# A change to a kernel

A Trainium2 kernel in raw Bass. Each change is traced through the code before it is run; then its result is given, and at the end why.

## The inputs

From the reference program:

~~~python
kernel_name = 'mk_gnn_preln_d4_gnn_r16_f1f02d'
~~~

The reference program's inputs, by name, type and shape:

~~~text
x: float32 [6250, 128]
src: int32 [100000]
dst: int32 [100000]
edge_attr_128: float32 [100000, 128]
edge_type_2: int32 [100000]
edge_type_200: int32 [100000]
L0_gnn_W1: float32 [128, 128]
L0_gnn_W2: float32 [128, 128]
L0_gnn_W3: float32 [128, 128]
L0_gnn_re_attention_weight: float32 [200]
L0_gnn_u: float32 [384]
L0_gnn_en_weight: float32 [128, 128]
L0_gnn_re_weight: float32 [128, 128]
L0_gnn_re_specific_attention: float32 [128]
L1_gnn_W: float32 [128, 128]
L1_gnn_att_src: float32 [8, 16]
L1_gnn_att_dst: float32 [8, 16]
L1_gnn_bias: float32 [128]
L2_gnn_w_self_W: float32 [128, 128]
L2_gnn_w_self_b: float32 [128]
L2_gnn_w_nei_W: float32 [128, 128]
L2_gnn_w_edge_W: float32 [128, 128]
L3_gnn_W_data: float32 [128, 128]
L3_gnn_b_data: float32 [128]
L3_gnn_W_control: float32 [128, 128]
L3_gnn_b_control: float32 [128]
L3_gnn_W_self: float32 [128, 128]
L3_gnn_b_self: float32 [128]
~~~

## The kernel

This version passes the check below. Parts that the changes do not touch are left out, as marked.

~~~python
from contextlib import ExitStack
import concourse.bass as bass
from concourse import mybir
ALU = mybir.AluOpType
ACT = mybir.ActivationFunctionType
F32 = mybir.dt.float32
BF16 = mybir.dt.bfloat16
I32 = mybir.dt.int32
AX_X = mybir.AxisListType.X
RADD = bass.bass_isa.ReduceOp.add
N = 6250
D = 128
E = 100000
NREL = 200
EP, EC = 125, 800
CUT = 96
NT = 49
NP = NT * 128
NW = 25
WN = 256
NT0 = E // 128 + NW
ND = 49
WD = 128
NTL = 830
NTB = 7
BIG = 1.0e30
PAD = 256 << 21
LAST = E - 128
SC_BRANCH, SC_FIRST = 88, 128
GS = 11
BANKS, ADD_LAG = (0, 1, 2, 3, 6, 7), 8
NG = -(-NT0 // GS)
NL1 = 832
NC1 = NL1 // 16
LAG0 = GS + 11
SLOTS = 36
SLOTS0, LATE0, LATE1 = 36, 8, 4
ACT_NORMS = (2, 3)
LAG1 = 36
class Count:
    def __init__(self, sem):
        self.sem, self.n, self.at = sem, 0, {}
    def one(self, name=None):
        self.n += 1
        if name is not None:
            self.at[name] = self.n
        return 1
def program(nc, x, src, dst, edge_attr_128, edge_type_2, edge_type_200,
# ... lines 49 to 53 left out
    with ctx:
        def sb(name, shape, dt=F32):
            return ctx.enter_context(nc.sbuf_tensor(name, shape, dt))
        def sem(name):
            return ctx.enter_context(nc.semaphore(name))
        def dram(name, shape, dt=F32):
            return nc.dram_tensor(name, shape, dt).ap()
        WTAB = sb("WTAB", [64, NTB * 128], I32)
        XS = sb("XS", [128, NT, D])
        HN = sb("HN", [128, NT, 144])
        RA = sb("RA", [128, 6528])
        RB = sb("RB", [128, NW * 292])
        RC = sb("RC", [128, 6528])
        RING = sb("RING", [128, 34, 145])
        WTAB0, WTAB1 = WTAB[0:1, :], WTAB[32:33, :]
        GR = RING[:, :, :].rearrange("p a b -> p (a b)")
        IDX0 = sb("IDX0", [128, NTB * 128], I32)
        KEY0 = sb("KEY0", [128, NTB * 128])
# ... lines 72 to 76 left out
        OH = sb("OH", [128, 4, WN])
        OHB = sb("OHB", [128, 4, WN], BF16)
        OHT = sb("OHT", [128, 4, WN], BF16)
        IOTA = sb("IOTA", [128, WN])
        IOTAB = sb("IOTAB", [128, WN], BF16)
        IOI = sb("IOI", [128, WN], I32)
        IDENT = sb("IDENT", [128, 128])
        IDENTB = sb("IDENTB", [128, 128], BF16)
        TRI = sb("TRI", [128, 128])
        ONES = sb("ONES", [128, 128])
        BD = sb("BD", [128, 8])
        WT = sb("WT", [128, 12, 128])
        RHS1 = sb("RHS1", [128, 144])
        ADC = sb("ADC", [128, 16])
        COLS = sb("COLS", [128, 16])
        RELB = sb("RELB", [128, NREL])
        BIAS1 = sb("BIAS1", [128, D])
        ROWS = sb("ROWS", [1, 512])
        AD3 = sb("AD3", [128, 50, 24], BF16)
        ST = sb("ST", [128, 640])
        SI = sb("SI", [128, 64], I32)
        RDEG = sb("RDEG", [128, NT])
        CUM0 = sb("CUM0", [128, NW])
        TWI = sb("TWI", [128, 16], I32)
        PS = [ctx.enter_context(nc.psum_tensor(f"PS{i}", [128, 512], F32)) for i in range(8)]
        TAB = [dram(f"TAB{i}", (NP, D)) for i in range(3)]
        TABQ = dram("TABQ", (NP, 132))
        TABG = dram("TABG", (NP, 136))
# ... lines 105 to 108 left out
        RECX = dram("RECX", (E // 16 + 1, 128), I32)
        RECA = dram("RECA", (E, 2), I32)
        RECB = dram("RECB", (E, 2), I32)
        EA = dram("EA", (E, D))
        TW0 = dram("TW0", (NTB, 128), I32)
        TW1 = dram("TW1", (NTB, 128), I32)
        TBT = dram("TBT", (NTB, 128), I32)
        KFD = dram("KFD", (128, NTB * 128))
        I3D = dram("I3D", (128, NTB * 128), I32)
        ATTD = dram("ATTD", (128, NW * WN))
# ... lines 119 to 139 left out
        s_oh, s_mm, s_ad = sem("onehots"), sem("summed"), sem("added")
        nrm = [Count(sem(f"norm{i}")) for i in range(4)]
        s_root, s_tr, s_te, s_rel = sem("roots"), sem("transposed"), sem("evacuated"), sem("relu_rows")
        s_tab = [sem(f"tab{i}_put") for i in range(3)]
        s_tabq, s_tabg, s_tabn = sem("tabq_put"), sem("tabg_put"), sem("tabn_put")
        s_tabm = [sem(f"tabm_put{i}") for i in range(2)]
        s_rec0 = sem("rec0_rows")
        s_wsel = sem("weights_v")
        misc, s_misc_t = Count(sem("misc_v")), sem("misc_t")
        s_hn_t, s_hn, s_acc_t, s_acc, s_tq = sem("rows_t"), sem("rows_tanh"), sem("cols_t"), sem("cols_tanh"), sem("q_col")
        s_pb_t, s_pb = sem("pb_t"), sem("pb")
        s_score, soft = sem("scores"), Count(sem("soft_v"))
        s_got, s_gmax, s_gmax_t, s_gm2, s_gm2_t, s_gm3 = (sem("group_got"), sem("group_max"), sem("group_max_t"), sem("group_max2"),
                                                          sem("group_max2_t"), sem("group_run"))
        s_fac, s_shift, s_exp = sem("group_fac"), sem("group_shift"), sem("group_exp")
        s_ohb, s_oh0, s_mm0, s_ad0 = sem("att_onehot"), sem("att_weighted"), sem("att_summed"), sem("att_added")
        fin0, s_end_a, s_fin_p = Count(sem("att_end_v")), sem("ends_a"), sem("att_end_p")
        s_x1_t, s_x1, s_hw_t, s_hw = sem("x1_t"), sem("x1_v"), sem("hw_t"), sem("hw")
        pre1 = Count(sem("gat_prep_v"))
        s_klast, s_kfl = sem("key_ends_t"), sem("key_firsts")
        s_ob, s_tp, s_oc, s_lk, s_ox, s_gx, s_mb, s_ab = (sem("g_onehot"), sem("g_turned"), sem("g_turned_sb"), sem("g_look"),
                                                          sem("g_onehot32"), sem("g_weighted"), sem("g_summed"), sem("g_added"))
        chain, s_ct, s_ca, s_scaled = Count(sem("chain_v")), sem("chain_t"), sem("chain_a"), sem("g_rescaled")
        s_scw = sem("g_rescaled_rows")
        s_bias = sem("bias")
        s_nr = [sem(f"normed{i}") for i in range(4)]
        post = Count(sem("post_v"))
        s_wtr_t, s_wtr = sem("wtr_t"), sem("wtr")
        s_attl, s_own_t, own = sem("att_load"), sem("own_t"), Count(sem("own_v"))
        s_n3_t, s_n3, s_t3_t, s_t3 = sem("nei_t"), Count(sem("nei_v")), sem("tab3_t"), sem("tab3_a")
        s_brow, s_bs, s_i3l, s_self_t, s_self = sem("b_rows"), sem("b_self"), sem("i3_load"), sem("self_t"), sem("self_a")
        s_out_t, s_out_v, s_out = sem("out_t"), sem("out_v"), sem("out_put")
        def edges(ap):
            return ap.rearrange("(p c) -> p c", c=EC)
        def slot(k, dt=I32):
            v = RA[0:EP, k * EC:(k + 1) * EC]
            return v if dt is F32 else v.bitcast(dt)
        def slotb(k, dt=I32):
            v = RC[0:EP, k * EC:(k + 1) * EC]
            return v if dt is F32 else v.bitcast(dt)
        work2 = RING[:, 0:6, :].rearrange("p a b -> p (a b)")[:, 0:EC]
        ringf = RING[:, 6:34, :].rearrange("p a b -> p (a b)")
        def rs(k):
            return ringf[0:EP, k * EC:(k + 1) * EC]
        posi0, v0, v1 = slotb(4), slotb(5), slot(4)
        FLG = SI[:, 41:42]
        FIRST = RB[0:EP, 0:NW * CUT]
        BUFS = [RECA, RECB]
        EID = rs(4).bitcast(I32)
        VP = RB[0:EP, 0:2 * EC].bitcast(I32).rearrange("p (c k) -> p c k", k=2)
        GKI, GPI = rs(3).bitcast(I32), RB[0:EP, 4 * EC:5 * EC].bitcast(I32)
        GROWS = RB[0:EP, 5 * EC:5 * EC + 16 * 128].rearrange("p (a d) -> p a d", d=128)
        tf = ST[:, 320:327]
        cnt1 = ST[:, 384:384 + ND]
        RR = RC[:, 0:NTB * 128].rearrange("p (b l) -> p b l", l=128)
        RRI = RR.bitcast(I32)
        RL = RC[:, NTB * 128:NTB * 128 + 128].bitcast(I32)
        RLF = RC[:, NTB * 128 + 128:NTB * 128 + 256]
        HNF = HN[:, :, :].rearrange("p a b -> p (a b)")
        KR = [HNF[:, k * 896:(k + 1) * 896].rearrange("p (b l) -> p b l", l=128) for k in range(5)]
        DI1 = HNF[:, 5 * 896:6 * 896].bitcast(I32).rearrange("p (b l) -> p b l", l=128)
        GD = GR[:, 0:SLOTS * 128].rearrange("p (a d) -> p a d", d=128)
        ATT = RB[:, 0:NW * WN]
        ACC = RA[:, 0:NW * WN]
        HF = HN[:, :, 0:128]
# ... lines 205 to 207 left out
        TYP, KEYA = SC1, SC1
# ... lines 209 to 211 left out
        PB = RB[:, 0:NW * WN]
# ... lines 213 to 216 left out
        S0, QE = SC1, SC2
        MG, FG, ZG = ST[:, 0:80], ST[:, 80:160], ST[:, 160:240]
        GM, SW = ST[:, 240:320], ST[:, 320:352]
        MR = ST[0:1, 352:356]
        junk = RC[:, 0:2 * WN].rearrange("p (a b) -> p a b", b=WN)
        STARTS, SEENBY, SHARES = RC[:, 896:896 + NG], RC[:, 1024:1024 + NW * NG], RC[:, 2944:2944 + NW * NG]
        RG0 = GR[:, 0:SLOTS0 * 132].rearrange("p (a d) -> p a d", d=132)
        MX = MG[:, NG - 1:NG]
        AR = ST[:, 0:NT * 8].rearrange("p (t h) -> p t h", h=8)
        AF = RC[:, 0:NT * 8].rearrange("p (t h) -> p t h", h=8)
        OBR = RA[:, 0:52 * 64].bitcast(BF16).rearrange("p (a b) -> p a b", b=WD)
        OHQ = OH[:, :, :].rearrange("p a b -> p (a b)").rearrange("p (a b) -> p a b", b=WD)
        OHTQ = OHT[:, :, :].rearrange("p a b -> p (a b)").rearrange("p (a b) -> p a b", b=WD)
        AC1 = RB[:, :].rearrange("p (n f) -> p n f", f=146)
        GRP = [g.rearrange("p (a f) -> p a f", f=146) for g in (GR[:, 0:2336], GR[:, 2336:4672], RC[:, 4192:6528])]
        ECH = [RC[:, 0:128], RC[:, 128:256]]
        K8, KT = RC[:, 256:384], RC[:, 384:512]
        BN = RC[:, 512:640]
        FW, FV, RV, RW = (RC[:, 640 + 128 * k:768 + 128 * k] for k in range(4))
        AEC, DCH = RC[:, 1152:1280], RC[:, 1280:1408]
        NER, NBR, NBB, KLR = RC[0:1, 1408:2240], RC[0:1, 2240:3072], RC[0:1, 3072:3904], WE0[0:1, 0:NL1]
        TR17, V17 = ST[0:1, 0:136], ST[0:1, 136:272]
        F17 = [ST[0:1, 272:408], ST[0:1, 408:544]]
        CFR = RC[0:1, 3904:4032]
        TRB, VBR = WE0[0:1, 384:512], WE0[0:1, 640:768]
        FBR, CBR = WE0[0:1, 0:128], WE0[0:1, 128:256]
        OHR, OHN = WE0[0:1, 256:384], WE0[0:1, 512:640]
        R18, DR = ST[0:1, 544:562], ST[0:1, 562:570]
        F18 = ST[:, 576:594]
        KFR = SC2[0:1, 0:NL1]
        SN = [SC1[:, 0:392], SC1[:, 400:792], SC2[:, 0:392], SC2[:, 400:792], RC[:, 1024:1416], WE0[:, 0:392], WE0[:, 400:792]]
        n8 = [s.rearrange("p (t h) -> p t h", h=8) for s in SN]
        CT, CT2 = WE0[:, 800:849], RC[:, 1416:1416 + NT]
        SUMS, DEN, SM, DEG = AC1[:, 0:NT, 0:128], AC1[:, 0:NT, 128:136], AC1[:, 0:NT, 136:144], AC1[:, 0:NT, 144]
        S4 = SUMS.rearrange("p t (h c) -> p t h c", c=16)
        H4 = HN[:, :, 0:128].rearrange("p t (h c) -> p t h c", c=16)
        SELF = HN[:, :, 136:144]
        WTR = [RC[:, k * 128:(k + 1) * 128] for k in range(6)]
        HT = RA[:, 0:NP]
        AG = RB[:, 0:NW * WN]
        ATC = HNF[:, 0:NW * WN]
        NM = ATC[:, 0:NP].rearrange("p (t d) -> p t d", d=128)
        T3v = TAB3.rearrange("(t p k) d -> p t (k d)", p=128, k=2)
        STAGE = [RC[:, 768 + 2048 * k:768 + 2048 * (k + 1)].rearrange("p (a b) -> p a b", b=256) for k in range(2)]
        BROW = RC[:, 4864:5120]
        bs, mv, sd, rd = (ST[:, 0:6 * NT], ST[:, 6 * NT:8 * NT], ST[:, 8 * NT:9 * NT], ST[:, 9 * NT:10 * NT])
        mvv = mv.rearrange("p (t k) -> p t k", k=2)
        NB = [ST[:, 490:490 + NT], RC[:, 450:450 + NT], ST[:, 490:490 + NT], ST[:, 490:490 + NT]]
        def span8(g):
            return 8 * g, min(8 * g + 8, NT)
        def fours(k0, k1):
            return [(a, min(a + 4, k1)) for a in range(k0, k1, 4)]
        def v8(ap):
            return ap.rearrange("p (g h) -> p g h", h=8)
        def rows_of(t):
            return GRP[(t // 16) % 3][:, t % 16, :]
        def group_of(g):
            return slice(g * GS, min(g * GS + GS, NT0))
        def landed(e, k, t):
            q = t // 4
            if k == ATTR:
                e.wait_ge(s_land[q % 8], 16 * counted(q, 8, NTL))
            else:
                e.wait_ge(s_ring[q % 16], 16 * (seen[k][q % 16] + counted(q, 16, ROW_PASSES[k])))
        def counted(q, n_sems, n):
            return 4 * (q // n_sems) + min(4, n - 4 * q)
        ATTR, SUM0, SCORES, GAT, MEAN, TYPED = 0, 1, 4, 5, 6, 7
        ROW_PASSES = (NTL, NT0, NT0, NT0, NT0, NL1, NTL, NTL)
# ... lines 285 to 287 left out
        before, fours_before = {}, {}
# ... lines 289 to 291 left out
        def one_hot(t, wide):
            if wide:
                return OHW12[:, t % 12, :]
            return OHN8[:, t % 12, :] if t % 12 < 8 else OHN4[:, t % 12 - 8, :]
        def sums_of(t, wide):
            if wide:
                return PS[BANKS[t % 12 // 2]][:, t % 2 * WN:t % 2 * WN + WN]
            return PS[BANKS[t % 12 // 4]][:, t % 4 * WD:t % 4 * WD + WD]
        def att_one_hot(t):
            return OH[:, t % 4, :] if t % 8 < 4 else OH4[:, t % 4, :]
        def att_sums(t):
            return PS[t % 12 // 2][:, t % 2 * WN:t % 2 * WN + WN]
        def gat_sums(t):
            return PS[t % 6 // 2][:, t % 2 * 146:t % 2 * 146 + 146]
        used = []
        def window(e, regs, tab, t, n=NW):
            if t % 16 == 0:
                for r in regs:
                    e.free_register(r)
                used.append(t)
                regs[:] = [e.alloc_register(f"w_{len(used)}_{i}") for i in range(16)]
                e.load(regs, tab[0:1, t:t + 16], bass_reorder=False)
            return e.snap(regs[t % 16], donate=True, min_val=0, max_val=n - 1)
        block = ctx.enter_context(nc.Block())
        @block.vector
        def _(v):
            def own_done(c):
                if c.n:
                    v.wait_ge(c.sem, c.n)
# ... lines 321 to 383 left out
            def pack():
                v.tensor_scalar(v0, slot(0), 255, 21, ALU.bitwise_and, ALU.logical_shift_left).then_inc(prep.sem, prep.one())
                v.wait_ge(s_dst, 16)
                own_done(prep)
                v.tensor_scalar(wi, slot(1), 8, None, ALU.logical_shift_left).then_inc(prep.sem, prep.one())
                own_done(prep)
                v.tensor_tensor(v0, v0, wi, ALU.bitwise_or).then_inc(prep.sem, prep.one())
                v.wait_ge(s_types, 32)
                own_done(prep)
                v.tensor_tensor(v0, v0, slot(2), ALU.bitwise_or).then_inc(prep.sem, prep.one("v0"))
# ... lines 394 to 442 left out
            def windows(cum, wout):
                v.memset(wout, 0.0).then_inc(prep.sem, prep.one())
                for b in range(1, NW):
                    v.wait_ge(prep.sem, prep.n)
                    v.scalar_tensor_tensor(out=wout, in0=tf, scalar=cum[:, b - 1:b], in1=wout, op0=ALU.is_ge,
                                           op1=ALU.add).then_inc(prep.sem, prep.one())
                v.wait_ge(prep.sem, prep.n)
# ... lines 450 to 501 left out
            def decode(di, dst_f, srci, sh, mask):
                if mask is None:
                    v.tensor_scalar(di, srci, sh, None, ALU.arith_shift_right).then_inc(prep.sem, prep.one())
                else:
                    v.tensor_scalar(di, srci, sh, mask, ALU.arith_shift_right, ALU.bitwise_and).then_inc(prep.sem, prep.one())
                v.wait_ge(prep.sem, prep.n)
                v.tensor_copy(dst_f, di).then_inc(prep.sem, prep.one())
                v.wait_ge(prep.sem, prep.n)
# ... lines 510 to 513 left out
            KA = KR[3]
# ... lines 515 to 538 left out
            def columns(dst_t, banks, turn):
                for half, (a, b) in enumerate(((0, 4), (4, NTB))):
                    v.wait_ge(s_col_t, turn + half + 1)
                    v.tensor_copy(dst_t[:, a * 128:b * 128], PS[banks[half]][:, 0:(b - a) * 128]).then_inc(cols.sem, cols.one())
# ... lines 543 to 548 left out
            def wsel(t):
                if t >= 2:
                    v.wait_ge(s_wsel, t - 1)
                v.scalar_tensor_tensor(out=wsel_s[:, (t % 2) * NREL:(t % 2 + 1) * NREL], in0=IOTA[:, 0:NREL],
                                       scalar=TYP[:, t:t + 1], in1=RELB[:, :], op0=ALU.is_equal, op1=ALU.mult,
                                       accum_out=WE0[:, t:t + 1]).then_inc(s_wsel, 1)
            def own_term(t):
                if t % 16 != 1 or not 1 <= t // 16 <= NT:
                    return
                k = t // 16 - 1
                v.wait_ge(s_own_t, k + 1)
                v.tensor_scalar(NM[:, k, :], PS[4][:, 0:128], RDEG[:, k:k + 1], None, ALU.mult).then_inc(own.sem, own.one())
                v.wait_ge(own.sem, own.n)
                v.tensor_tensor(NM[:, k, :], NM[:, k, :], PS[5][:, 0:128], ALU.add).then_inc(own.sem, own.one())
            def sum_pass(i, acc, tab, key, weighted=False, choose=False, own_terms=False):
                n, base, base4 = ROW_PASSES[i], before[i], fours_before[i]
                width, blocks = (WN, NW) if weighted else (WD, ND)
                for t in range(n + ADD_LAG):
# ... lines 567 to 584 left out
                    if t >= ADD_LAG:
# ... lines 586 to 591 left out
                        sl = acc[:, bass.ds(w * width, width)]
                        v.tensor_tensor(sl, sl, sums_of(k, weighted), ALU.add).then_inc(s_ad, 1)
                v.wait_ge(s_ad, base + n)
            v.memset(ATT, 0.0).then_inc(misc.sem, misc.one())
# ... lines 596 to 599 left out
            def stats(i, g):
                c, (k0, k1) = nrm[i], span8(g)
                own_done(c)
                for t in range(k0, k1):
                    v.bn_stats(bs[:, 6 * t:6 * t + 6], XS[:, t, :]).then_inc(c.sem, c.one())
                v.wait_ge(c.sem, c.n)
                for t in range(k0, k1):
                    v.bn_aggr(mv[:, 2 * t:2 * t + 2], bs[:, 6 * t:6 * t + 6]).then_inc(c.sem, c.one())
                v.wait_ge(c.sem, c.n)
                v.tensor_scalar(sd[:, k0:k1], mvv[:, k0:k1, 1], 1.0e-5, None, ALU.add).then_inc(c.sem, c.one(("sd", g)))
            def scale(i, g):
                c, (k0, k1) = nrm[i], span8(g)
                v.wait_ge(s_root, 7 * i + g + 1)
                v.reciprocal(rd[:, k0:k1], sd[:, k0:k1]).then_inc(c.sem, c.one())
                v.wait_ge(c.sem, c.n)
                for t in range(k0, k1):
                    v.tensor_scalar(HN[:, t, 0:128], XS[:, t, :], mvv[:, t, 0:1], rd[:, t:t + 1], ALU.subtract,
                                    ALU.mult).then_inc(c.sem, c.one(("hn", t)))
            def factors(i, g):
                c, (k0, k1) = nrm[i], span8(g)
                v.wait_ge(s_root, 7 * i + g + 1)
                v.reciprocal(rd[:, k0:k1], sd[:, k0:k1]).then_inc(c.sem, c.one())
                v.wait_ge(c.sem, c.n)
                v.scalar_tensor_tensor(out=NB[i][:, k0:k1], in0=mvv[:, k0:k1, 0], scalar=-1.0, in1=rd[:, k0:k1], op0=ALU.mult,
                                       op1=ALU.mult).then_inc(c.sem, c.one(("nb", g)))
            v.wait_ge(s_x, 32)
            v.memset(RA[:, NP:NW * WN], 0.0).then_inc(misc.sem, misc.one())
            for g in range(8):
                if g < 7:
# ... lines 629 to 642 left out
            v.wait_ge(s_par, 16 * 24)
            v.tensor_copy(U3B, COLS[:, 2:3].to_broadcast([128, 128])).then_inc(misc.sem, misc.one("u3b"))
            v.wait_ge(s_misc_t, 1)
            v.tensor_copy(V3R, PS[4][:, 0:128]).then_inc(misc.sem, misc.one("v3"))
# ... lines 647 to 670 left out
            v.tensor_copy(COLS[:, 9:10], PS[5][:, 1:2]).then_inc(misc.sem, misc.one())
            v.tensor_copy(V1B, COLS[:, 6:7].to_broadcast([128, 128])).then_inc(misc.sem, misc.one("v1b"))
            v.wait_ge(s_pb_t, 13)
            v.wait_ge(s_tabq, 16 * 7)
            v.memset(ACC, 0.0).then_inc(misc.sem, misc.one())
            v.memset(ZG, 0.0).then_inc(misc.sem, misc.one("zg"))
            v.tensor_scalar(WE0[:, 0:NT0], KEY0[:, 0:NT0], 255.5, -BIG, ALU.is_gt, ALU.mult).then_inc(misc.sem, misc.one())
            own_done(misc)
            v.wait_ge(s_pb, 13)
            regs2 = [v.alloc_register(f"w_v2{i}") for i in range(16)]
            def between(t):
# ... lines 682 to 691 left out
                elif t == 8:
                    v.tensor_scalar(STARTS, IOTA[:, 0:NG], float(GS), None, ALU.mult).then_inc(misc.sem, misc.one())
                elif t == 10:
                    own_done(misc)
                    v.tensor_tensor(SEENBY.rearrange("p (w g) -> p w g", g=NG), STARTS.unsqueeze(1).to_broadcast([128, NW, NG]),
                                    CUM0[:, :].unsqueeze(2).to_broadcast([128, NW, NG]), ALU.is_lt).then_inc(misc.sem, misc.one())
            def score(t):
                w = window(v, regs, WTAB0, t)
                if t >= 2:
                    v.wait_ge(s_score, t - 1)
                v.scalar_tensor_tensor(out=junk[:, t % 2, :], in0=IOTA[:, :], scalar=KEY0[:, t:t + 1],
                                       in1=PB[:, bass.ds(w * WN, WN)], op0=ALU.is_equal, op1=ALU.mult,
                                       accum_out=S0[:, t:t + 1]).then_inc(s_score, 1)
            def group_step(g, k):
                sl = group_of(g)
                cut = min(sl.stop, -(-(sl.start + 1) // SLOTS0) * SLOTS0)
                if k == 1:
                    v.wait_ge(s_score, sl.stop)
                    for q in range(sl.start // 4, (sl.stop - 1) // 4 + 1):
                        landed(v, SCORES, 4 * q)
                    for a, b in ((sl.start, cut), (cut, sl.stop)):
                        if a < b:
                            got = v.tensor_tensor(S0[:, a:b], S0[:, a:b], RG0[:, a % SLOTS0:a % SLOTS0 + b - a, 128], ALU.add)
                    got.then_inc(s_got, 1)
                elif k == 2:
                    v.wait_ge(s_got, g + 1)
                    v.tensor_scalar(S0[:, sl], S0[:, sl], COLS[:, 9:10], None, ALU.add).then_inc(soft.sem, soft.one())
                elif k == 3:
                    v.wait_ge(soft.sem, soft.n)
                    v.scalar_tensor_tensor(out=QE[:, sl], in0=S0[:, sl], scalar=0.01, in1=S0[:, sl], op0=ALU.mult,
                                           op1=ALU.max).then_inc(soft.sem, soft.one())
                elif k == 4:
                    v.wait_ge(soft.sem, soft.n)
                    v.tensor_tensor(QE[:, sl], QE[:, sl], WE0[:, sl], ALU.add).then_inc(soft.sem, soft.one())
                elif k == 5:
                    v.wait_ge(soft.sem, soft.n)
                    v.tensor_reduce(GM[:, g:g + 1], QE[:, sl], AX_X, ALU.max).then_inc(s_gmax, 1)
                elif k == 6:
                    v.wait_ge(s_gmax_t, g + 1)
                    v.tensor_reduce(MR[:, g % 4:g % 4 + 1], PS[6][0:1, g % 2 * 128:g % 2 * 128 + 128], AX_X,
                                    ALU.max).then_inc(s_gm2, 1)
                elif k == 7:
                    v.wait_ge(s_gm2_t, g + 1)
                    if g:
                        v.wait_ge(s_gm3, g)
                        v.tensor_tensor(MG[:, g:g + 1], MG[:, g - 1:g], PS[7][:, g % 2:g % 2 + 1], ALU.max).then_inc(s_gm3, 1)
                    else:
                        v.tensor_copy(MG[:, 0:1], PS[7][:, 0:1]).then_inc(s_gm3, 1)
                else:
                    v.wait_ge(s_gm3, g + 1)
                    v.tensor_scalar(QE[:, sl], QE[:, sl], MG[:, g:g + 1], None, ALU.subtract).then_inc(s_shift, 1)
            for t in range(NT0 + LAG0 + LATE0 + GS):
                between(t)
                if t < NT0:
                    score(t)
                for k, at in enumerate((3, 3, 3, 4, 4, 6, 8, 8)):
                    g, r = divmod(t - GS - at, GS)
                    if r == 0 and 0 <= g < NG:
                        group_step(g, k + 1)
                a = t - LAG0
                if 0 <= a < NT0 and a % 4 == 0:
                    b = min(a + 4, NT0)
                    if a >= 8:
                        v.wait_ge(s_ad0, a - 8)
                        v.wait_ge(s_oh0, a // 4 - 1)
                    v.tensor_tensor((OHB, OHT)[a // 4 % 2][:, 0:b - a, :], IOTAB[:, :].unsqueeze(1).to_broadcast([128, b - a, WN]),
                                    KEY0[:, a:b].unsqueeze(2).to_broadcast([128, b - a, WN]), ALU.is_equal).then_inc(s_ohb, 1)
                a = t - LAG0 - LATE0
                if 0 <= a < NT0:
                    w = window(v, regs2, WTAB0, a)
                    sl = ACC[:, bass.ds(w * WN, WN)]
                    if a:
                        v.wait_ge(s_ad0, a)
                    if a % GS == 0:
                        v.wait_ge(s_fac, a // GS + 1)
                    if a % 4 == 0:
                        v.wait_ge(s_mm0, a // 4 + 1)
                    if a % GS == 0:
                        v.scalar_tensor_tensor(out=sl, in0=sl, scalar=FG[:, a // GS:a // GS + 1], in1=att_sums(a),
                                               op0=ALU.mult, op1=ALU.add).then_inc(s_ad0, 1)
                    else:
                        v.tensor_tensor(sl, sl, att_sums(a), ALU.add).then_inc(s_ad0, 1)
            v.wait_ge(s_exp, NG)
            v.wait_ge(s_ad0, NT0)
            v.tensor_scalar(GM[:, 0:NG], MG[:, 0:NG], MX, None, ALU.subtract).then_inc(fin0.sem, fin0.one("gm"))
            v.wait_ge(s_end_a, 1)
# ... lines 778 to 781 left out
            v.tensor_tensor(SHARES.rearrange("p (w g) -> p w g", g=NG), SEENBY.rearrange("p (w g) -> p w g", g=NG),
                            GM[:, 0:NG].unsqueeze(1).to_broadcast([128, NW, NG]), ALU.mult).then_inc(fin0.sem, fin0.one())
            own_done(fin0)
            v.tensor_reduce(SW[:, 0:NW], SHARES.rearrange("p (w g) -> p w g", g=NG), AX_X, ALU.max).then_inc(fin0.sem, fin0.one())
# ... lines 786 to 790 left out
            def pre1_rows(g):
                k0, k1 = span8(g)
                for k in range(k0, k1, 2):
                    c, q = min(k + 2, k1), k // 4
                    v.wait_ge(s_x1_t, q + 1)
                    x1 = v.scalar_tensor_tensor(
                        out=XS[:, k:c, :],
                        in0=PS[4 + q % 2][:, (k % 4) * 128:(k % 4 + c - k) * 128].rearrange("p (a b) -> p a b", b=128),
                        scalar=SW[:, k // 2:k // 2 + 1], in1=XS[:, k:c, :], op0=ALU.mult, op1=ALU.add)
                    x1.then_inc(s_x1, 1)
                v.wait_ge(s_x1, (k1 + 1) // 2)
# ... lines 802 to 856 left out
            def chain_step(c, k):
                E_, G_ = ECH[c % 2], GRP[c % 3]
# ... lines 859 to 890 left out
                elif k == 10:
                    v.tensor_tensor(v8(CFR), fw.rearrange("p (h g) -> p g h", g=17)[:, 0:16, :],
                                    ne.unsqueeze(2).to_broadcast([1, 16, 8]), ALU.add).then_inc(chain.sem, chain.one(("cf", c)))
                elif k == 11:
                    v.wait_ge(s_ct, 7 * c + 3)
# ... lines 896 to 915 left out
                elif k == 18:
                    v.tensor_scalar(OHR, IOTA[0:1, 0:WD], key, None, ALU.is_equal).then_inc(chain.sem, chain.one())
                elif k == 19:
                    v.tensor_scalar(OHN, IOTA[0:1, 0:WD], key, None, ALU.not_equal).then_inc(chain.sem, chain.one(("ohr", c)))
# ... lines 920 to 940 left out
            def chain_part(t, part):
                for first, last, at in ((1, 1, 5), (2, 4, 6), (5, 7, 8), (8, 10, 10), (11, 14, 12), (15, 19, 14),
                                        (20, 22, 16), (23, 25, 18), (26, 26, 21)):
                    c, r = divmod(t - 15 - at, 16)
                    if r == 0 and 0 <= c < NC1:
                        n = last - first + 1
                        for k in range(first + part * n // 3, first + (part + 1) * n // 3):
                            chain_step(c, k)
            def rescale(c):
                w = window(v, regs, WTAB1, 16 * c, ND)
                block_ = RB[:, bass.ds(w * 146, 146)]
                v.wait_ge(chain.sem, chain.at[("fac", c)])
                if c:
                    v.wait_ge(s_ab, 16 * c)
                a = block_[:, 0:128].rearrange("p (h k) -> p h k", k=16)
                v.tensor_tensor(a, a, F18[:, 0:8].unsqueeze(2).to_broadcast([128, 8, 16]), ALU.mult).then_inc(s_scw, 1)
                a = block_[:, 128:146]
                v.tensor_tensor(a, a, F18, ALU.mult).then_inc(s_scaled, 1)
                return w
# ... lines 960 to 1000 left out
            def by_head(a):
                return a.unsqueeze(2).to_broadcast([128, NT, 8])
# ... lines 1003 to 1031 left out
            def weighted(g):
                k0, k1 = span8(g)
                for i, (rows_, share) in enumerate(((S4, n8[3]), (H4, n8[4]))):
                    v.tensor_tensor(rows_[:, k0:k1], rows_[:, k0:k1],
                                    share[:, k0:k1, :].unsqueeze(3).to_broadcast([128, k1 - k0, 8, 16]),
                                    ALU.mult).then_inc(post.sem, post.one((f"w{i}", g)))
            def pre2_rows(g):
                k0, k1 = span8(g)
                c = nrm[2]
                v.wait_ge(post.sem, post.at[("w0", g)])
                v.tensor_tensor(XS[:, k0:k1, :], XS[:, k0:k1, :], SUMS[:, k0:k1, :], ALU.add).then_inc(c.sem, c.one())
                v.wait_ge(post.sem, post.at[("w1", g)])
                v.wait_ge(c.sem, c.n)
                v.tensor_tensor(XS[:, k0:k1, :], XS[:, k0:k1, :], HF[:, k0:k1, :], ALU.add).then_inc(c.sem, c.one())
# ... lines 1046 to 1076 left out
            def typed_rows(g):
                k0, k1 = span8(g)
                for k in range(k0, k1, 2):
                    n = min(2, k1 - k)
                    v.wait_ge(s_t3_t, min(k + 2, NT))
                    if k == k0 and g >= 2:
                        v.wait_ge(s_tabm[g % 2], 16 * (g // 2))
                    v.tensor_tensor(STAGE[g % 2][:, k - k0:k - k0 + n, :],
                                    PS[(k // 2) % 4][:, 0:256 * n].rearrange("p (a b) -> p a b", b=256),
                                    BROW.unsqueeze(1).to_broadcast([128, n, 256]), ALU.add).then_inc(s_t3, 1)
            own_done(own)
            v.wait_ge(s_brow, 32)
            for g in range(9):
# ... lines 1090 to 1094 left out
                if g >= 2:
                    typed_rows(g - 2)
            v.memset(RB[:, NP:NW * WN], 0.0).then_inc(post.sem, post.one())
            own_done(post)
            v.wait_ge(s_self, 13)
# ... lines 1100 to 1106 left out
        def _(t_):
            def turn_four(bank, src_of, a, b, s):
                for k in range(a, b):
                    i = t_.transpose(bank[:, (k - a) * 128:(k - a + 1) * 128], src_of(k), IDENT[:, :])
                    if k == b - 1:
                        i.then_inc(s, 1)
            def totals(counts, s):
                t_.matmul(PS[0][:, 0:counts.shape[1]], TRI[0:EP, :], counts, start=True, stop=True).then_inc(s, 1)
                t_.matmul(PS[1][:, 0:counts.shape[1]], ONES[0:EP, :], counts, start=True, stop=True).then_inc(s, 1)
# ... lines 1116 to 1132 left out
            def columns(rows, banks):
                for half, (a, b) in enumerate(((0, 4), (4, NTB))):
                    turn_four(PS[banks[half]], lambda k: rows[:, k, :], a, b, s_col_t)
# ... lines 1136 to 1162 left out
            def all_added(i):
                t_.wait_ge(s_ad, before[i] + ROW_PASSES[i])
            t_.wait_ge(cols.sem, 10)
            sum_pass(ATTR)
            def turn_rows(i, g):
                k0, k1 = span8(g)
                for a, b in fours(k0, k1):
                    q = a // 4
                    if i in ACT_NORMS:
                        t_.wait_ge(s_nr[i], b)
                    else:
                        t_.wait_ge(nrm[i].sem, nrm[i].at[("hn", b - 1)])
                    if q >= 2:
                        t_.wait_ge(s_te, 13 * i + q - 1)
                    turn_four(PS[6 + q % 2], lambda k: HN[:, k, 0:128], a, b, s_tr)
# ... lines 1178 to 1223 left out
            for t in range(NT0 + LAG0 + LATE0 + GS):
# ... lines 1225 to 1227 left out
                        continue
                    if k == 5:
                        t_.wait_ge(s_gmax, g + 1)
                        if g >= 2:
                            t_.wait_ge(s_gm3, g - 1)
                        t_.matmul(PS[6][0:1, g % 2 * 128:g % 2 * 128 + 128], GM[:, g:g + 1], IDENT[:, :], start=True,
                                  stop=True).then_inc(s_gmax_t, 1)
                    else:
                        t_.wait_ge(s_gm2, g + 1)
                        t_.matmul(PS[7][:, g % 2:g % 2 + 1], ONES[0:1, :], MR[:, g % 4:g % 4 + 1], start=True,
                                  stop=True).then_inc(s_gm2_t, 1)
                a = t - LAG0
                if 0 <= a < NT0:
                    if a % 4 == 0:
                        t_.wait_ge(s_oh0, a // 4 + 1)
                        landed(t_, SCORES, a)
                    m = t_.matmul(att_sums(a), RG0[:, a % SLOTS0, 0:128], att_one_hot(a), start=True, stop=True)
                    if a % 4 == 3 or a == NT0 - 1:
                        m.then_inc(s_mm0, 1)
            t_.wait_ge(s_ad0, NT0)
            def turn_sums(g):
                k0, k1 = span8(g)
                for a, b in fours(k0, k1):
                    q = a // 4
                    if q >= 2:
                        t_.wait_ge(s_x1, 2 * q - 2)
                    turn_four(PS[4 + q % 2], lambda k: ACC[:, k * 128:(k + 1) * 128], a, b, s_x1_t)
            turn_sums(0)
            n_hw = 0
            for g in range(8):
                if g < 6:
# ... lines 1259 to 1356 left out
            def neighbours(g):
                k0, k1 = span8(g)
                for a, b in fours(k0, k1):
                    q = a // 4
                    if q >= 2:
                        t_.wait_ge(s_n3.sem, s_n3.at[("x", 4 * q - 5)])
                    for k in range(a, b):
                        m = t_.matmul(PS[4 + q % 2][:, (k % 4) * 128:(k % 4 + 1) * 128], AG[:, k * 128:(k + 1) * 128], WTR[1],
                                      start=True, stop=True)
                    m.then_inc(s_n3_t, 1)
# ... lines 1367 to 1393 left out
        def _(a_):
# ... lines 1395 to 1403 left out
            a_.dma_start(COLS[:, 5:6], att_dst.rearrange("h (c k) -> (h c) k", k=1)).then_inc(s_par, 16)
            a_.dma_start(RELB[:, :], relw.rearrange("(a n) -> a n", a=1).to_broadcast([128, NREL])).then_inc(s_par, 16)
            a_.dma_start(BIAS1[:, :], gbias.rearrange("(a n) -> a n", a=1).to_broadcast([128, D])).then_inc(s_par, 16)
            for k, b in enumerate((w_self_b, b_data, b_control, b_self)):
                a_.dma_start(ROWS[:, k * 128:(k + 1) * 128], b.rearrange("(a n) -> a n", a=1)).then_inc(s_par, 16)
            def root(i, g):
                k0, k1 = span8(g)
                a_.wait_ge(nrm[i].sem, nrm[i].at[("sd", g)])
                a_.activation(sd[:, k0:k1], sd[:, k0:k1], ACT.Sqrt).then_inc(s_root, 1)
            def turned(i, g, to, free=None):
                k0, k1 = span8(g)
                for a, b in fours(k0, k1):
                    q = a // 4
                    a_.wait_ge(s_tr, 13 * i + q + 1)
                    a_.activation(to[:, a * 128:b * 128], PS[6 + q % 2][:, 0:(b - a) * 128], ACT.Relu).then_inc(s_te, 1)
            def normed(i, g):
                k0, k1 = span8(g)
                a_.wait_ge(nrm[i].sem, nrm[i].at[("nb", g)])
                for t in range(k0, k1):
                    a_.activation(HN[:, t, 0:128], XS[:, t, :], ACT.Relu, bias=NB[i][:, t:t + 1],
                                  scale=rd[:, t:t + 1]).then_inc(s_nr[i], 1)
            def relu_rows(i, g):
                k0, k1 = span8(g)
                a_.wait_ge(s_tr, 13 * i + (k1 - 1) // 4 + 1)
                a_.activation(HN[:, k0:k1, 0:128], HN[:, k0:k1, 0:128], ACT.Relu).then_inc(s_rel, 1)
            a_.wait_ge(s_v1, 16)
            for g in range(8):
# ... lines 1431 to 1436 left out
                a_.wait_ge(s_tab[layer], 16 * 7)
                for g in range(13):
                    k0, k1 = 4 * g, min(4 * g + 4, NT)
                    a_.wait_ge(s_hn_t, 13 * layer + g + 1)
                    a_.activation(HN[:, k0:k1, 0:128], PS[4 + g % 3][:, 0:(k1 - k0) * 128].rearrange("p (a b) -> p a b", b=128),
                                  ACT.Tanh).then_inc(s_hn, 1)
                for g in range(13):
                    a, b = 512 * g, min(512 * g + 512, NW * WN)
                    a_.wait_ge(s_acc_t, 13 * layer + g + 1)
                    a_.activation(ACC[:, a:b], PS[g % 4][:, 0:b - a], ACT.Tanh).then_inc(s_acc, 1)
            a_.wait_ge(s_attd, 16)
            for g in range(13):
                a, b = 512 * g, min(512 * g + 512, NW * WN)
                a_.wait_ge(s_pb_t, g + 1)
                a_.activation(PB[:, a:b], PS[g % 4][:, 0:b - a], ACT.Copy).then_inc(s_pb, 1)
            for t in range(NT0 + LAG0 + LATE0 + GS):
                g, r = divmod(t - GS - 8, GS)
                if r == 0 and 0 <= g < NG:
                    sl = group_of(g)
                    a_.wait_ge(s_gm3, g + 1)
                    a_.activation(FG[:, g:g + 1], MG[:, g:g + 1], ACT.Exp, bias=MG[:, max(g - 1, 0):max(g - 1, 0) + 1],
                                  scale=-1.0).then_inc(s_fac, 1)
                    a_.wait_ge(s_shift, g + 1)
                    a_.activation(S0[:, sl], QE[:, sl], ACT.Exp, accum_out=ZG[:, g:g + 1]).then_inc(s_exp, 1)
                a = t - LAG0
                if 0 <= a < NT0:
                    if a % 4 == 0:
                        a_.wait_ge(s_ohb, a // 4 + 1)
                        if a >= 8:
                            a_.wait_ge(s_mm0, a // 4 - 1)
                        b = min(a + 4, NT0)
                        a_.wait_ge(s_exp, (b - 1) // GS + 1)
                        for i in range(a, b):
                            o = a_.activation(att_one_hot(i), (OHB, OHT)[i // 4 % 2][:, i % 4, :], ACT.Copy, scale=S0[:, i:i + 1])
                        o.then_inc(s_oh0, 1)
            a_.wait_ge(fin0.sem, fin0.at["gm"])
            a_.activation(GM[:, 0:NG], GM[:, 0:NG], ACT.Exp).then_inc(s_end_a, 1)
            n_hw = 0
            for g in range(8):
                if g < 7:
                    root(1, g)
                if g:
                    turned(1, g - 1, ACC)
                    k0, k1 = span8(g - 1)
                    for a in range(k0, k1, 3):
                        b = min(a + 3, k1)
                        a_.wait_ge(s_hw_t, n_hw + 1)
                        a_.activation(HN[:, a:b, :], PS[n_hw % 4][:, 0:(b - a) * 144].rearrange("p (a b) -> p a b", b=144),
                                      ACT.Copy).then_inc(s_hw, 1)
                        n_hw += 1
            a_.wait_ge(pre1.sem, pre1.at["all"])
            def chain_step(c, k):
                G_ = GRP[c % 3]
                if k == 0:
                    if c:
                        a_.wait_ge(s_ct, 7 * c - 1)
                    a_.activation(v8(K8), SC2[:, 16 * c:16 * c + 16].unsqueeze(2).to_broadcast([128, 16, 8]),
                                  ACT.Copy).then_inc(s_ca, 1)
                elif k == 1:
                    a_.wait_ge(s_ct, 7 * c + 1)
                    if c:
                        a_.wait_ge(chain.sem, chain.at[("f", c - 1)])
                    a_.activation(KT, PS[6][:, 128:256], ACT.Copy).then_inc(s_ca, 1)
                elif k == 2:
                    if c:
                        a_.wait_ge(chain.sem, chain.at[("sc3", c - 1)])
                    a_.activation(TR17.rearrange("p (h g) -> p h g", g=17)[:, :, 1:17],
                                  NBR[:, 16 * c:16 * c + 16].unsqueeze(1).to_broadcast([1, 8, 16]), ACT.Copy).then_inc(s_ca, 1)
                    a_.activation(V17.rearrange("p (h g) -> p h g", g=17)[:, :, 0:1],
                                  F17[(c - 1) % 2].rearrange("p (h g) -> p h g", g=17)[:, :, 16:17],
                                  ACT.Copy).then_inc(s_ca, 1)
                elif k == 4:
                    if c:
                        a_.wait_ge(chain.sem, chain.at[("sc5", c - 1)])
                    a_.activation(TRB.rearrange("p (h g) -> p h g", g=16),
                                  NBB[:, 16 * c:16 * c + 16].unsqueeze(1).to_broadcast([1, 8, 16]), ACT.Copy).then_inc(s_ca, 1)
                elif k == 7:
                    a_.wait_ge(chain.sem, chain.at[("dch", c)])
                    a_.activation(G_[:, :, 136:144], v8(PS[6][:, 256:384]), ACT.Copy).then_inc(s_ca, 1)
                    a_.activation(G_[:, :, 128:136], v8(DCH), ACT.Exp).then_inc(s_ca, 1)
                    a_.wait_ge(chain.sem, chain.at[("dr", c)])
                    a_.activation(R18[:, 0:8], DR, ACT.Exp).then_inc(s_ca, 1)
            for t in range(NL1 + LAG1 + LATE1):
                if t < NL1 and t % 4 == 3:
# ... lines 1521 to 1524 left out
                    a_.activation(OHTQ[:, 4 * (q % 2):4 * (q % 2) + 4, :],
                                  PS[3 + q % 2][:, 0:256].bitcast(BF16).rearrange("p (a b) -> p a b", b=WD),
                                  ACT.Copy).then_inc(s_oc, 1)
                for k, at in ((0, 5), (1, 7), (2, 8), (4, 12), (7, 19)):
                    c, r = divmod(t - 15 - at, 16)
# ... lines 1530 to 1532 left out
                if 0 <= a < NL1 and a % 4 == 0:
                    q = a // 4
                    a_.wait_ge(s_ob, q + 1)
                    if q >= 2:
                        a_.wait_ge(s_mb, 2 * q - 2)
                    a_.activation(OHQ[:, 4 * (q % 2):4 * (q % 2) + 4, :], OBR[:, a % 52:a % 52 + 4, :], ACT.Copy).then_inc(s_ox, 1)
            a_.wait_ge(post.sem, post.at["d0"])
            a_.activation(SN[3], SN[0], ACT.Exp).then_inc(s_end_a, 1)
            a_.wait_ge(post.sem, post.at["d1"])
            a_.activation(SN[4], SN[1], ACT.Exp).then_inc(s_end_a, 1)
            a_.wait_ge(s_wtr_t, 1)
            a_.activation(RC[:, 0:512], PS[4][:, :], ACT.Copy).then_inc(s_wtr, 1)
            a_.wait_ge(s_wtr_t, 2)
            a_.activation(RC[:, 512:768], PS[5][:, 0:256], ACT.Copy).then_inc(s_wtr, 1)
            for g in range(8):
                if g < 7:
# ... lines 1549 to 1559 left out
            for g in range(13):
                a, b = 512 * g, min(512 * g + 512, NP)
                a_.wait_ge(s_self_t, g + 1)
                a_.activation(AG[:, a:b], PS[4 + g % 4][:, 0:b - a], ACT.Identity, bias=COLS[:, 15:16]).then_inc(s_self, 1)
        @block.gpsimd
        def _(p):
            def affine(t_, op, fill, pattern, cm, base):
                p.affine_select(out=t_, in_=t_, compare_op=op, fill=fill, base=base, pattern=pattern,
                                channel_multiplier=cm).then_inc(s_const, 1)
# ... lines 1569 to 1577 left out
            affine(BD[:, :], ALU.is_ge, 0.0, [[16, 8]], -1, 15)
            p.iota(IOI[:, :], pattern=[[1, WN]], base=0, channel_multiplier=0).then_inc(s_const, 1)
            p.iota(SI[:, 0:NTB], pattern=[[128, NTB]], base=0, channel_multiplier=1).then_inc(s_const, 1)
            p.wait_ge(s_const, 9)
            p.tensor_copy(IOTA[:, :], IOI[:, :]).then_inc(s_const, 1)
            p.tensor_copy(IOTAB[:, :], IOI[:, :]).then_inc(s_const, 1)
            p.tensor_copy(IDENTB[:, :], IDENT[:, :]).then_inc(s_const, 1)
            p.memset(XS[:, NT - 1, :], 0.0).then_inc(s_const, 1)
# ... lines 1586 to 1588 left out
            def scatter(c):
                if c >= 8:
                    p.wait_ge(s_put[c % 8], 16 * (c // 8))
                p.indirect_dma_start(REC0, bass.IndirectOffsetOnAxis(ap=posi0[:, c:c + 1], axis=0), v0[:, c:c + 1],
                                     None).then_inc(s_put[c % 8], 16)
# ... lines 1594 to 1631 left out
            def gathers(i, table, idx):
                n, base4 = ROW_PASSES[i], fours_before[i]
                for t in range(n):
                    if t >= SLOTS and t % 4 == 0:
                        p.wait_ge(s_mm, base4 + (t - SLOTS) // 4 + 1)
                    p.indirect_dma_start(GD[:, t % SLOTS, :], None, table,
                                         bass.IndirectOffsetOnAxis(ap=idx[:, t:t + 1], axis=0)).then_inc(s_ring[t // 4 % 16], 16)
# ... lines 1639 to 1735 left out
            def put_rows(table, src_v, k0, k1, s):
                s_.dma_start(table.rearrange("(t p) d -> p t d", p=128)[:, k0:k1, :], src_v[:, k0:k1, :]).then_inc(s, 16)
# ... lines 1738 to 1780 left out
_INS = ['x', 'src', 'dst', 'edge_attr_128', 'edge_type_2', 'edge_type_200', 'L0_gnn_W1', 'L0_gnn_W2', 'L0_gnn_W3',
# ... lines 1782 to 1785 left out
_OUTS = [((6250, 128), 'float32')]
def kernel(**inputs):
# ... lines 1788 to 1793 left out
    for name in _INS:
        a = _np.ascontiguousarray(inputs[name])
        arrays[f"in_{name}_dram"] = a
        args.append(nc.dram_tensor(f"in_{name}_dram", a.shape, _mybir.dt.from_np(a.dtype), kind="ExternalInput").ap())
    for i, (shape, dtype) in enumerate(_OUTS):
        dt = _mybir.dt.from_np(_np.dtype(dtype))
        args.append(nc.dram_tensor(f"out_{i}_dram", shape, dt, kind="ExternalOutput").ap())
# ... lines 1801 to 1804 left out
~~~

## The check

Each version is built for the chip and then run in the instruction-level simulator with its race detector on. The run must end, and the outputs must be finite and agree with the reference within bounds. A version can fail by a data race, a semaphore race, a deadlock, NaN or inf, wrong values, a read of memory that it has not written, or a refusal by the build. The simulator fills memory that was never written with NaN and refuses most reads of bytes that still belong to an earlier tile. The race detector takes semaphore waits and drains, with what follows from them, as order. Queue order serves between TensorE's matmuls and transposes, except in the row-tile case below; on another engine it does not order a compute instruction's write after an earlier compute instruction's read, whatever the distance. It also counts as data races, when nothing orders them, two engines on one PSUM bank and 32-partition quadrant, reads included; two matmuls from different row tiles of one tiling mode into one bank and quadrant; and two Pool instructions in which different Q7 cores both read or both write the same 16 partitions, the cores being counted from each operand's start partition. A wait on an engine's compute instruction covers its earlier compute instructions. Most reads of SBUF or PSUM bytes last written under another tensor's name are refused, padding included.

## Change 1, to the kernel above

~~~diff
--- before.py
+++ after.py
@@ -152,7 +152,7 @@
         s_got, s_gmax, s_gmax_t, s_gm2, s_gm2_t, s_gm3 = (sem("group_got"), sem("group_max"), sem("group_max_t"), sem("group_max2"),
                                                           sem("group_max2_t"), sem("group_run"))
         s_fac, s_shift, s_exp = sem("group_fac"), sem("group_shift"), sem("group_exp")
-        s_ohb, s_oh0, s_mm0, s_ad0 = sem("att_onehot"), sem("att_weighted"), sem("att_summed"), sem("att_added")
+        s_dist, s_slope, s_oh0, s_mm0, s_ad0 = sem("att_distance"), sem("att_slope"), sem("att_weighted"), sem("att_summed"), sem("att_added")
         fin0, s_end_a, s_fin_p = Count(sem("att_end_v")), sem("ends_a"), sem("att_end_p")
         s_x1_t, s_x1, s_hw_t, s_hw = sem("x1_t"), sem("x1_v"), sem("hw_t"), sem("hw")
         pre1 = Count(sem("gat_prep_v"))
@@ -748,14 +748,6 @@
                     g, r = divmod(t - GS - at, GS)
                     if r == 0 and 0 <= g < NG:
                         group_step(g, k + 1)
-                a = t - LAG0
-                if 0 <= a < NT0 and a % 4 == 0:
-                    b = min(a + 4, NT0)
-                    if a >= 8:
-                        v.wait_ge(s_ad0, a - 8)
-                        v.wait_ge(s_oh0, a // 4 - 1)
-                    v.tensor_tensor((OHB, OHT)[a // 4 % 2][:, 0:b - a, :], IOTAB[:, :].unsqueeze(1).to_broadcast([128, b - a, WN]),
-                                    KEY0[:, a:b].unsqueeze(2).to_broadcast([128, b - a, WN]), ALU.is_equal).then_inc(s_ohb, 1)
                 a = t - LAG0 - LATE0
                 if 0 <= a < NT0:
                     w = window(v, regs2, WTAB0, a)
@@ -1240,6 +1232,8 @@
                 if 0 <= a < NT0:
                     if a % 4 == 0:
                         t_.wait_ge(s_oh0, a // 4 + 1)
+                        if a >= 8:
+                            t_.wait_ge(s_ad0, a - 8)
                         landed(t_, SCORES, a)
                     m = t_.matmul(att_sums(a), RG0[:, a % SLOTS0, 0:128], att_one_hot(a), start=True, stop=True)
                     if a % 4 == 3 or a == NT0 - 1:
@@ -1449,6 +1443,14 @@
                 a, b = 512 * g, min(512 * g + 512, NW * WN)
                 a_.wait_ge(s_pb_t, g + 1)
                 a_.activation(PB[:, a:b], PS[g % 4][:, 0:b - a], ACT.Copy).then_inc(s_pb, 1)
+            def distances(a):
+                b = min(a + 4, NT0)
+                if a >= 8:
+                    a_.wait_ge(s_oh0, a // 4 - 1)
+                for i in range(a, b):
+                    d = a_.activation((OHB, OHT)[i // 4 % 2][:, i % 4, :], IOTA[:, :], ACT.Abs, bias=KEY0[:, i:i + 1], scale=-1.0)
+                d.then_inc(s_dist, 1)
+            distances(0)
             for t in range(NT0 + LAG0 + LATE0 + GS):
                 g, r = divmod(t - GS - 8, GS)
                 if r == 0 and 0 <= g < NG:
@@ -1458,17 +1460,21 @@
                                   scale=-1.0).then_inc(s_fac, 1)
                     a_.wait_ge(s_shift, g + 1)
                     a_.activation(S0[:, sl], QE[:, sl], ACT.Exp, accum_out=ZG[:, g:g + 1]).then_inc(s_exp, 1)
+                    a_.wait_ge(s_exp, g + 1)
+                    a_.activation(QE[:, sl], S0[:, sl], ACT.Copy, scale=-2.0).then_inc(s_slope, 1)
                 a = t - LAG0
-                if 0 <= a < NT0:
-                    if a % 4 == 0:
-                        a_.wait_ge(s_ohb, a // 4 + 1)
-                        if a >= 8:
-                            a_.wait_ge(s_mm0, a // 4 - 1)
-                        b = min(a + 4, NT0)
-                        a_.wait_ge(s_exp, (b - 1) // GS + 1)
-                        for i in range(a, b):
-                            o = a_.activation(att_one_hot(i), (OHB, OHT)[i // 4 % 2][:, i % 4, :], ACT.Copy, scale=S0[:, i:i + 1])
-                        o.then_inc(s_oh0, 1)
+                if 0 <= a < NT0 and a % 4 == 0:
+                    b = min(a + 4, NT0)
+                    if a + 4 < NT0:
+                        distances(a + 4)
+                    a_.wait_ge(s_dist, a // 4 + 1)
+                    if a >= 8:
+                        a_.wait_ge(s_mm0, a // 4 - 1)
+                    a_.wait_ge(s_slope, (b - 1) // GS + 1)
+                    for i in range(a, b):
+                        o = a_.activation(att_one_hot(i), (OHB, OHT)[i // 4 % 2][:, i % 4, :], ACT.Relu, bias=S0[:, i:i + 1],
+                                          scale=QE[:, i:i + 1])
+                    o.then_inc(s_oh0, 1)
             a_.wait_ge(fin0.sem, fin0.at["gm"])
             a_.activation(GM[:, 0:NG], GM[:, 0:NG], ACT.Exp).then_inc(s_end_a, 1)
             n_hw = 0
~~~

### Trace

1. Hunks in order.
 - Semaphores: `s_ohb` goes, `s_dist` and `s_slope` come, so one more in total.
 - Vector: the block that wrote `OHB`/`OHT` with `is_equal` goes, with its waits on `s_ad0` (a - 8) and `s_oh0` (a // 4 - 1).
 - TensorE: a wait on `s_ad0` (a - 8) is added before the matmuls into `att_sums(a)` (PSUM banks 0 to 5).
 - ScalarE: `distances(a)` writes |KEY0 - IOTA| into `OHB`/`OHT`, and is called once before the loop.
 - ScalarE: `QE[:, sl]` is overwritten with -2·S0. The one-hot Copy becomes a Relu with bias `S0` and scale `QE`, and calls of `distances(a + 4)` are added.

2. Arithmetic. Does the Relu form give the same weighted one-hot? The Trainium skill's ScalarE page gives func(scale·in + bias) as one fused multiply-add. For d = 0 the result is Relu(S0) = S0, and S0 is an exponential, so not negative. For d = 1 it is S0 - 2·S0 = -S0, hence 0; a larger d is more negative. Keys and IOTA are integers. `PAD = 256 << 21` and the mask `KEY0 > 255.5` indicate a pad key of 256, so d runs up to 256, which bf16 holds exactly. A larger integer distance might round in bf16 but would stay at least 1. On a pad, QE is about -1e30 before the exponential, so S0 = 0 and the slope is zero times a finite d: no NaN. The values agree.

3. Legality. `IOTA`, `KEY0`, `S0` and `QE` are fp32 in SBUF. Bias and scale as `[128,1]` columns together already occur in `normed`. Abs, Relu and Copy are described as filler functions of every table set, so Exp needs no other set. The members `ACT.Abs` and `Copy` with scale -2.0 fit the page's account.

4. First write of `OHB` by `distances(0)`. It now runs before the loop, where Vector formerly wrote at t = 22. Can it collide with older users? ScalarE has just done `a_.wait_ge(s_pb_t, g + 1)` up to g = 12, that is 13. That wait covers TensorE's earlier matmuls, among them the sum passes that read one-hots, and the Vector writes those waited on. The views behind `OHW12`, `OHN8`, `V1B` and `wsel_s` are left out. `V1B` is counted as "v1b" on `misc` ahead of Vector's wait on `s_pb_t` 13.

5. Reads in `distances`. Who wrote `KEY0` and `IOTA`, and is ScalarE after them? `KEY0` comes in preparation, through the column copies counted on `cols`. Vector counts "v1b" on `misc` after those copies, TensorE waits for it before the matmuls counted on `s_pb_t`, and `s_pb_t` carries that on. `IOTA` is a Pool copy ahead of `IOTAB` under `s_const`. The exact Vector wait is left out, but Vector's preparation comes before the column copies. Both tensors are read under their own names.

6. Turn-over of `OHB`/`OHT`. Buffer = (i // 4) % 2. `distances(0)` writes OHB.
 - At t = 22, a = 0, `distances(4)` writes OHT with no wait: first use.
 - At a = 4, `distances(8)` waits `s_oh0` ≥ 1: group 0's Relus have read OHB.
 - At a = 400, `distances(404)` waits `s_oh0` ≥ 100: groups 0 to 99 are done, and group 99 (tiles 396 to 399) used the same buffer as group 101.
 - NT0 = 781 + 25 = 806. At a = 800 `distances(804)` writes two tiles; at a = 804 the test 808 < 806 fails.
 - Total `s_dist` is 202, and the wait at a = 804 is 202.
 The read follows `a_.wait_ge(s_dist, a // 4 + 1)`. Only the last Abs of a group increments, but a wait on an engine's compute instruction covers its earlier compute instructions. Each self-wait names an instruction issued earlier in ScalarE's program, so none can hang.

7. `QE` overwritten. Could the new Copy hit a reader of the old values? Vector's reduce and subtract come before `s_shift` g + 1, which ScalarE awaits. The Exp reading QE is ScalarE's own, and queue order alone would not do; `a_.wait_ge(s_exp, g + 1)` closes both that write-after-read and the read of fresh `S0`. Other groups use other columns. In a later phase SC2 is reused: Vector waits `s_ad0` ≥ NT0, which rests on `s_mm0` and so on every `s_oh0`, hence on the Relus' reads of QE.

8. Slope availability. Group g's slope is issued at t = 11g + 19. The one-hot for a is issued at t = a + 22 and needs group (a + 3) // 11.
 - a = 0: group 0, t = 19 against 22.
 - a = 8: group 1, t = 30 and t = 30, with the slope earlier in the loop body.
 - a = 804: b = 806, group 73, t = 822 against 826.
 Always issued first. The last group (803 to 805) uses the same slice.

9. `OH` slots. `att_one_hot` has eight tiles. At a = 8 the wait `s_mm0` ≥ 1 covers tiles 0 to 3, which are overwritten. The first writes used to follow Vector's t = 22 through `s_ohb`, and now follow its t = 19 through `s_shift` 1. Between these Vector issues `score` into `junk` and `S0`, the adds not having begun; `between` is partly left out, and its printed arms at 8 and 10 lie before.

10. PSUM turn-over. Vector's removed wait on `s_ad0` used to protect banks by way of `s_ohb`. Is the new TensorE wait enough? Slot = a % 12, two per bank.
 - a = 8: `s_ad0` ≥ 0, and banks 4 and 5 are first used; Vector's older reads of `PS[4]` and `PS[5]` lie before the loop, ordered through `s_shift`, `s_slope` and `s_oh0`.
 - a = 12: `s_ad0` ≥ 4, so tiles 0 to 3 have left banks 0 and 1.
 - a = 404: `s_ad0` ≥ 396, so tiles 392 to 395 have left the same two banks.
 Vector may still read tiles a - 8 onward, in the four other banks. `PS[0]` to `PS[3]` were last read by ScalarE's PB copies, before `s_oh0`.

11. Deadlock. TensorE at iteration t waits for the add of tile a - 9, which Vector issues at t - 1. Vector at t - 1 needs `s_mm0` for tile a - 9's group, committed earlier by TensorE. Its group steps at 6 and 8 need TensorE's small matmuls; their iterations are left out and unchanged. `s_fac` for group g comes at ScalarE t = 11g + 19, against Vector's add at 11g + 30. ScalarE's `s_mm0` wait looks back two groups. Everything points backward.

12. Semaphores. One more is held; the full list is partly left out, so the total cannot be formed, though growth is one. `s_dist`, `s_slope` and `s_oh0` are each raised by ScalarE alone. No printed line still names `s_ohb`.

13. Weighing. The riskiest new accesses are the in-place overwrite of `QE`, closed by `a_.wait_ge(s_exp, g + 1)`, and the PSUM reuse, closed by `t_.wait_ge(s_ad0, a - 8)`. What remains open is an unseen alias of `OHB`. The forecast is that the version passes.

Verdict before the run: it passes the check (chance of passing: 87 in 100).

### Result

The version passed the check. It also gave the right result on a Trainium2 chip.

## Why change 1 passed

A near version failed with a data race:

~~~text
PsumBankConflict: PSUM bank conflict (core 0): PE WRITE(PS0) and the earlier DVE READ(PS0) both use PSUM bank 0, partitions 0-31, and nothing orders them: the earlier instruction is DVE instruction #7966 and engine PE is only synchronized with DVE instructions through #7963.
Prior Instruction I-34654 : DVE TensorTensor out=[dt.float32@RA_set:R[DVE_tmp_34659][[6528, 128], [1, 256]]] in=[dt.float32@RA_set:R[DVE_tmp_34659][[6528, 128], [1, 256]], dt.float32@PS0_set+256:[[512, 128], [1, 256]]] op=AluOpType.add  update:S[att_added]++1
[cut]
~~~

From that version to this one:

~~~diff
--- before.py
+++ after.py
@@ -1233,4 +1233,6 @@
                     if a % 4 == 0:
                         t_.wait_ge(s_oh0, a // 4 + 1)
+                        if a >= 8:
+                            t_.wait_ge(s_ad0, a - 8)
                         landed(t_, SCORES, a)
                     m = t_.matmul(att_sums(a), RG0[:, a % SLOTS0, 0:128], att_one_hot(a), start=True, stop=True)
~~~

Change 1 removed the Vector `is_equal` block. Its `v.wait_ge(s_ad0, a - 8)` had reached TensorE through `s_ohb` and `s_oh0`, and had kept `att_sums(a)` from overwriting a bank before Vector had added its old tiles. ScalarE now makes the distances without Vector, so `s_oh0` carries Vector's progress only as far as `s_shift`. The new `t_.wait_ge(s_ad0, a - 8)` restores the order directly: at a = 12 it asks for 4, so tiles 0 to 3 have left banks 0 and 1.

The near version lacks those two lines. Its message pairs a PE write to PS0 with a DVE add reading `PS0_set+256`, which is a tile with t % 12 = 1. Likely this is tile 1 against the write of tile 12. That write needs the slope of group 1, hence Vector's subtract at t = 30. By the printed lines the add of tile 0, a score and the add of tile 1 follow, three instructions on, as #7966 is from #7963 (`between` is partly left out).

The rule, from the check and the PSUM page: two engines on one bank and quadrant need an order, reads included.

The trace in hindsight. Step 10 decided it: it saw that the removed Vector wait had protected the banks by way of `s_ohb`, and tested the new wait at a = 8, 12 and 404; recounted, all three hold, and tiles a - 8 onward do lie in the four other banks. The near version's message shows that race when the line is absent. Steps 4, 5, 9 and 12 leaned on left-out lines: the views behind the one-hots, the waits for `IOTA`, `between`, and the semaphore total. The pass settles these for the checker: no unseen alias of `OHB` raced, and the semaphores fitted. The chip run, reported as giving the right result, supports the Relu arithmetic of step 2.

To carry over. When work moves off an engine, list the waits in the removed block and check which later PSUM writes relied on them through a semaphore chain; each that no remaining chain orders needs its order restored, as here by a new wait where the bank is overwritten.
